# A change to a kernel

A Trainium2 kernel in raw Bass. Each change is traced through the code before it is run; then its result is given, and at the end why.

## The inputs

The reference program's inputs, by name, type and shape:

~~~text
L0_attn_x: float32 [4, 512, 128]
L0_attn_Wqa: float32 [128, 64]
L0_attn_Wqb: float32 [64, 128]
L0_attn_Wkva: float32 [128, 32]
L0_attn_Wkvb: float32 [32, 64]
L0_attn_Wout: float32 [128, 128]
L0_attn_bout: float32 [128]
L0_ffn_wi: float32 [512, 128]
L0_ffn_bi: float32 [512]
L0_ffn_wo: float32 [128, 512]
L0_ffn_bo: float32 [128]
L0_ffn_lora_A: float32 [8, 16, 128]
L0_ffn_lora_B: float32 [8, 512, 16]
L0_ffn_gate_w: float32 [8, 128]
L0_ffn_gate_b: float32 [8]
~~~

## The kernel

This version passes the check below. Parts that the changes do not touch are left out, as marked.

~~~python
from contextlib import ExitStack
import concourse.bass as bass
from concourse import mybir
ALU = mybir.AluOpType
ACT = mybir.ActivationFunctionType
AX = mybir.AxisListType
F32 = mybir.dt.float32
BF16 = mybir.dt.bfloat16
P = 128
LN_EPS = 1e-5
MASKED = -1e30
SLOTS = 8
MAX_ROW = 48
NPOS = 11
# ... lines 15 to 25 stand in the diff
def max_at(n, g, p):
    if p < MAX_UNITS - MAX_LEAD:
# ... lines 28 to 43 left out
def bass_preln_attention_moe_lora(nc: bass.Bass, x, w_q, w_kv, w_big, rows, tables, y):
    B, _, T, E = x.shape
    S = T * P
    D = 8
    H = E // D
    G = 4
    HG = H // G
    HK = H + G
    QL = w_q.shape[0]
    KVL = w_kv.shape[0]
    NE = 8
    R = P // NE
    FC = 4
    QKV = (HK + G) * D
    SCALE = float(D) ** -0.5
    assert S == 512 and E == P and HG == 4 and T == 4
    with ExitStack() as ctx:
        def sb(name, shape, dt=F32):
            return ctx.enter_context(nc.sbuf_tensor(name, shape, dt))
        def sem(name):
            return ctx.enter_context(nc.semaphore(name))
        wq_in = sb("wq_in", [QL, 2 * P])
        wkv_in = sb("wkv_in", [KVL, P + 2 * G * D])
        wbig = sb("wbig", [P, w_big.shape[1]])
        o = 0
# ... lines 69 to 76 stand in the diff
        bout_row, bo_row, gate_b_row = row_sb[:, 0:E], row_sb[:, E:2 * E], row_sb[:, 2 * E:2 * E + NE]
        tab_sb = sb("tab_sb", [P, 2 * T * D + NE])
        cos_t = tab_sb[:, 0:T * D].rearrange("p (t o d) -> p t o d", t=T, o=1)
        sin_t = tab_sb[:, T * D:2 * T * D].rearrange("p (t o d) -> p t o d", t=T, o=1)
        rank_row = tab_sb[:, 2 * T * D:2 * T * D + NE]
# ... lines 82 to 94 left out
        xn1_t = sb("xn1_t", [P, S])
# ... lines 96 to 98 left out
        rq = sb("rq", [P, T * H, D])
        rk = sb("rk", [P, T * G, D])
        rest_q = sb("rest_q", [P, T * H, D])
        rest_k = sb("rest_k", [P, T * G, D])
        q_parts = sb("q_parts", [P, T * H, SLOTS * D], BF16)
        k_parts = sb("k_parts", [P, T * G, 2, SLOTS * D], BF16)
        q_t = sb("q_t", [P, G, 2, S], BF16)
        k_t = sb("k_t", [P, G, 2, S], BF16)
        v_aug = sb("v_aug", [P, T, G, 32])
# ... lines 108 to 114 left out
        att = sb("att", [P, T, H, D])
        x_res = sb("x_res", [P, T, E])
        x_bias = sb("x_bias", [P, T, E])
        att_t = sb("att_t", [P, S])
        x1 = sb("x1", [P, T, E])
# ... lines 120 to 123 left out
        xn2 = sb("xn2", [P, T, E])
        xn2_t = sb("xn2_t", [P, S])
        logit = sb("logit", [P, T, NE])
        lmax = sb("lmax", [P, T])
# ... lines 128 to 138 stand in the diff
        hot_d = sb("hot_d", [P, T, NE])
        u = sb("u", [P, S])
        u1 = sb("u1", [P, T, NE, R])
        ud = sb("ud", [P, T, NE, R])
# ... lines 143 to 146 left out
        ffn = sb("ffn", [P, T, E])
# ... lines 148 to 150 left out
        sc_ps = ctx.enter_context(nc.psum_tensor("sc_ps", [P, 2, S], F32))
        pv_ps = ctx.enter_context(nc.psum_tensor("pv_ps", [P, S], F32))
# ... lines 153 to 158 stand in the diff
        tab_in = sem("tab_in")
        big_in = sem("big_in")
# ... lines 161 to 170 left out
        f_full = [sem("f_full0"), sem("f_full1")]
        passed = sem("passed")
        x1_done = sem("x1_done")
        logit_read = sem("logit_read")
        u_copied = sem("u_copied")
# ... lines 176 to 182 left out
        att_done = sem("att_done")
# ... lines 184 to 190 left out
        parts_done = sem("parts_done")
# ... lines 192 to 197 left out
        att_t_done = sem("att_t_done")
        stats2 = sem("stats2")
        rstd2_done = sem("rstd2_done")
        xn2_done = sem("xn2_done")
        xn2t_done = sem("xn2t_done")
# ... lines 203 to 209 left out
        ffn_done = sem("ffn_done")
        y_done = sem("y_done")
# ... lines 212 to 217 stand in the diff
        c_att = sem("c_att")
        c_ffn = sem("c_ffn")
        c_pool = sem("c_pool")
        c_pool2 = sem("c_pool2")
        HEAD_START = [(stats2, 1), (hid_done, FC), (ffn_done, 1), (y_done, 1), (y_out, 16)]
        block = ctx.enter_context(nc.Block())
        def a_jobs(first, last):
            jobs = []
            for g in range(G):
                if not (last and g >= 2):
                    jobs += [("q_t", g), ("k_t", g)]
                if g == 2 and not first:
# ... lines 230 to 232 left out
                if not (first and g == 0):
# ... lines 234 to 239 left out
        def a_index(b, name, g=0):
            if isinstance(b, int) and b < 0:
                return PRO_JOBS.index((name, g))
            if isinstance(b, int) and b == B:
                return a_index(B - 1, "out_t", 3) + 1 + LAST_JOBS.index((name, g))
            first, last = isinstance(b, int) and b == 0, isinstance(b, int) and b == B - 1
            k = a_jobs(first, last).index((name, g))
            if first:
                return len(PRO_JOBS) + k
            return (b - 1) * len(a_jobs(False, False)) + (len(PRO_JOBS) + len(a_jobs(True, False)) + k)
        def a_previous(b, name, g=0):
            if isinstance(b, int) and b < 0:
# ... lines 252 to 255 left out
            if isinstance(b, int) and b == B:
                k = LAST_JOBS.index((name, g))
                return [a_reader("out_t", 4 * B - 2), a_reader("out_t", 4 * B - 1), (ut_done, 2 * B - 1)][k]
            jobs = a_jobs(isinstance(b, int) and b == 0, isinstance(b, int) and b == B - 1)
            k = jobs.index((name, g))
            if k == 0:
                return a_reader("out_t", 4 * b - 2) if not isinstance(b, int) or b else a_reader("max_t", 0)
            before, at = jobs[k - 1]
            if before in ("u1_t", "ud_t"):
                return ut_done, 2 * b - 1 if before == "u1_t" else 2 * b
# ... lines 266 to 274 stand in the diff
            bank = f_bank(name)
            if name in F_PREP[bank]:
                ffns = 0 if isinstance(b, int) and b < 2 else b - 2
                preps, k = b, F_PREP[bank].index(name)
            else:
                ffns, k = b, F_FFN[bank].index(name)
                preps = min(b + 3, B) if isinstance(b, int) else b + 3
            return bank, len(F_FFN[bank]) * ffns + (len(F_PREP[bank]) * preps + k)
        def f_previous(b, name):
            bank = f_bank(name)
            if name in F_PREP[bank]:
                k = F_PREP[bank].index(name)
                if k > 0:
                    return [f_reader(b, F_PREP[bank][k - 1])]
                if isinstance(b, int) and b == 0:
                    return []
                if isinstance(b, int) and b == 1:
# ... lines 292 to 300 stand in the diff
            if name[0] == "c":
                if name[-1] == "+":
                    return hid_done, FC * (b + 1) + int(name[1]) + 1
# ... lines 304 to 310 stand in the diff
        def wait_apart(eng, semaphore, value):
            eng.wait_ge(semaphore, value)
            if not isinstance(value, int):
                eng.sem_inc(passed, 1)
        def rotation(t0, t1):
            both = raw[:, t0:t1, 0:HK * D].rearrange("p t (h d) -> p t h d", d=D)
            a, b, cos, sin = (v[:, t0:t1] for v in (rot_a, rot_b, cos_t, sin_t))
            n, h = t1 - t0, D // 2
            return [(a, both, cos.to_broadcast([P, n, HK, D])),
                    (b[:, :, :, 0:h], both[:, :, :, h:D], sin[:, :, :, 0:h].to_broadcast([P, n, HK, h])),
                    (b[:, :, :, h:D], both[:, :, :, 0:h], sin[:, :, :, h:D].to_broadcast([P, n, HK, h]))]
        def rotation_sums(t0, t1):
            return [(rq[:, t0 * H:t1 * H, :].rearrange("p (t h) d -> p t h d", h=H),
                     rot_a[:, t0:t1, 0:H, :], rot_b[:, t0:t1, 0:H, :]),
                    (rk[:, t0 * G:t1 * G, :].rearrange("p (t h) d -> p t h d", h=G),
                     rot_a[:, t0:t1, H:HK, :], rot_b[:, t0:t1, H:HK, :])]
        @block.sync
        def _(sp):
# ... lines 329 to 332 left out
            sp.dma_start(wbig[:, :], w_big).then_inc(big_in, 16)
            sp.dma_start(row_sb[:, :], rows.to_broadcast([P, 2 * E + NE])).then_inc(big_in, 16)
# ... lines 335 to 348 left out
            def step(b, first=False, last=False, load=True):
                for g in range(G):
# ... lines 351 to 354 left out
                    if not (last and g == 3):
                        max_rows(4 * b + g + 1, (g + 1) % G)
                    if g == 3 and not first:
# ... lines 358 to 360 left out
            step(0, first=True)
            with sp.Fori(1, B - 2) as b:
                step(b)
            step(B - 2, load=False)
            step(B - 1, last=True, load=False)
            store(B - 1)
            sp.wait_ge(y_out, 16 * (B + 1))
        @block.gpsimd
        def _(pool):
# ... lines 370 to 393 left out
            def rstd(stats, n, var, ve, out, chain, k, ready):
                wait_apart(pool, stats, n)
                nc.gpsimd.tensor_scalar(ve[:, :], var[:, :, 1], LN_EPS, None, ALU.add).then_inc(chain, 1)
                pool.wait_ge(chain, k)
# ... lines 398 to 408 stand in the diff
                for out, in0, in1 in rotation_sums(0, T):
                    last = nc.gpsimd.tensor_tensor(out, in0, in1, ALU.add)
                last.then_inc(rope_done, 1)
            def split_rests(b):
                pool.wait_ge(high_done, 2 * b + 1)
                nc.gpsimd.tensor_tensor(rest_q[:, :, :], rq[:, :, :], q_slots[:, :, 0, :], ALU.subtract)\
                  .then_inc(rest_done, 1)
                pool.wait_ge(high_done, 2 * b + 2)
                nc.gpsimd.tensor_tensor(rest_k[:, :, :], rk[:, :, :], k_slots[:, :, 0, 2, :], ALU.subtract)\
# ... lines 418 to 434 left out
            def add_out_bias(b):
# ... lines 436 to 438 left out
                nc.gpsimd.tensor_tensor(x_bias[:, :, :], x_res[:, :, :],
                                        bout_row.rearrange("p (o d) -> p o d", o=1).to_broadcast([P, T, E]),
                                        ALU.add).then_inc(bias_added, 1)
            def rstd2_of(b):
                rstd(stats2, b + 2, mv2, ve2, rstd2, c_pool2, b + 1, rstd2_done)
            def step(b, first=False, last=False):
                for g in range(G):
# ... lines 446 to 453 stand in the diff
                    if g == 0 and not first:
                        values(b, 3, 4)
                        add_out_bias(b - 1)
                    if g == 1 and not last:
                        split_rests(b + 1)
# ... lines 459 to 466 stand in the diff
            setup_others()
            pool.wait_ge(tab_in, 16)
            values(0, 0, 3)
            values(0, 3, 4)
            step(0, first=True)
            with pool.Fori(1, B - 1) as b:
                step(b)
            step(B - 1, last=True)
            add_out_bias(B - 1)
            rstd2_of(B - 1)
        @block.scalar
        def _(act):
            def a_read(b, name, g=0):
                act.wait_ge(a_full, a_index(b, name, g) + 1)
            def raw_copy(b, j):
                bank, k = f_use(b, f"qkv{j}")
                act.wait_ge(f_full[bank], k + 1)
# ... lines 484 to 486 left out
                nc.scalar.activation(raw[:, 2 * j:2 * j + 2, :],
                                     f_ps[:, bank, 0:2 * QKV].rearrange("p (t c) -> p t c", t=2), ACT.Copy)\
                  .then_inc(raw_done, 1)
            def k_t_copy(n, step, slot, g):
                a_read(step, "k_t", slot)
                wait_from(act, sc_full, EXP_UNITS * (n - 3))
                nc.scalar.activation(k_t[0:64, g, 0, :], a_bf[0:64, 0:S], ACT.Copy)
                nc.scalar.activation(k_t[64:P, g, 1, :], a_bf[64:P, 0:S], ACT.Copy).then_inc(kt_done, 1)
            def max_t_copy(n, step, slot):
                a_read(step, "max_t", slot)
                wait_from(act, max_rows_in, 32 * n)
                nc.scalar.activation(max_t[:, :, :], a_bf[0:6, :].rearrange("p (a q) -> p a q", a=2), ACT.Copy)\
# ... lines 499 to 504 left out
                  .then_inc(exp_done, 1)
            def o_copy(n):
# ... lines 507 to 512 stand in the diff
                nc.scalar.activation(out[:, :], f_ps[:, bank, :], ACT.Copy).then_inc(ready, 1)
            def a_copy(b, name, out):
                a_read(b + 1, name)
                nc.scalar.activation(out[:, :], a_ps[:, :], ACT.Copy).then_inc(ut_done, 1)
            def router_exp(b):
                act.wait_ge(logit_done, b + 1)
                nc.scalar.activation(ex[:, :, :], logit[:, :, :], ACT.Exp).then_inc(ex_done, 1)
            def relu(b, c):
                bank, k = f_use(b, f"c{c}")
                act.wait_ge(f_full[bank], k + 1)
                act.wait_ge(hid_done, FC * (b + 1))
# ... lines 524 to 535 stand in the diff
                    a_copy(b, "ud_t", ud_t)
                if (g, p) in RELU_AT:
                    relu(b, RELU_AT.index((g, p)))
            def step(b, first=False, last=False):
                for g in range(G):
                    n = 4 * b + g
# ... lines 542 to 548 stand in the diff
                        if g == 0 and p == 5 and not last:
                            f_copy(b + 1, "xn1_t", xn1_t, xn1t_done)
# ... lines 551 to 567 stand in the diff
            max_t_copy(0, -1, 0)
            act.wait_ge(big_in, 32)
            step(0, first=True)
            with act.Fori(1, B - 1) as b:
                step(b)
            step(B - 1, last=True)
            o_copy(4 * B - 1)
            for g in range(G):
                for p in range(NPOS):
                    ffn_task(B - 1, g, p)
        @block.vector
        def _(dve):
            def norm_stats(xs, st, mv, chain, k, ready):
# ... lines 581 to 586 left out
                last.then_inc(ready, 1)
            def normalise(xs, mv, rs, out, tiles, ready):
                for t in tiles:
                    last = nc.vector.tensor_scalar(out[:, t, :], xs[:, t, :], mv[:, t, 0:1], rs[:, t:t + 1],
                                                   ALU.subtract, ALU.mult)
                if t == T - 1:
                    last.then_inc(ready, 1)
# ... lines 594 to 600 left out
            def rotate_first(j):
                dve.wait_ge(raw_done, j + 1)
                dve.wait_ge(tab_in, 16)
                for out, in0, in1 in rotation(2 * j, 2 * j + 2):
                    last = nc.vector.tensor_tensor(out, in0, in1, ALU.mult)
                last.then_inc(c_rotate, 1)
                dve.wait_ge(c_rotate, j + 1)
                for out, in0, in1 in rotation_sums(2 * j, 2 * j + 2):
                    last = nc.vector.tensor_tensor(out, in0, in1, ALU.add)
                if j == 1:
                    last.then_inc(rope_done, 1)
# ... lines 612 to 625 stand in the diff
                dve.wait_ge(high_done, 2)
# ... lines 627 to 649 stand in the diff
                nc.vector.tensor_copy(q_t[:, g, :, :].rearrange("p a q -> p (a q)"), a_bf[:, :])\
                  .then_inc(qt_done, 1)
            def max_unit(n, g, k):
                t, h0, nh, width = max_place(k)
# ... lines 654 to 656 left out
                src = max_ps[:, (g + k) % 2, 0:nh * width].rearrange("p (h k) -> p h k", h=nh)
                nc.vector.tensor_reduce(neg_max[:, t, h0:h0 + nh], src, AX.X, ALU.max, negate=True)\
                  .then_inc(max_done, 1)
            def split_max(n):
# ... lines 661 to 664 left out
                nc.vector.tensor_tensor(max_rest[:, :, :], neg_max[:, :, :], max_parts[:, :, :, 0], ALU.subtract)\
# ... lines 666 to 669 left out
                nc.vector.tensor_tensor(max_parts[:, :, :, 2], max_rest[:, :, :], max_parts[:, :, :, 1], ALU.subtract)\
                  .then_inc(max_parts_done, 1)
            def normalise_att(n, b, step, slot, g):
                dve.wait_ge(a_full, a_index(step, "out_t", slot) + 1)
                v = a_ps[:, :].rearrange("p (t h d) -> p t h d", t=T, h=HG)
                nc.vector.reciprocal(rcp[:, :, :], v[:, :, :, D]).then_inc(c_att, 1)
                dve.wait_ge(c_att, n + 1)
                if g == 0:
                    wait_from(dve, att_t_done, b)
                nc.vector.tensor_tensor(att[:, :, HG * g:HG * g + HG, :], v[:, :, :, 0:D],
                                        rcp[:, :, :].rearrange("p t (h o) -> p t h o", o=1)
                                        .to_broadcast([P, T, HG, D]), ALU.mult).then_inc(att_done, 1)
            def att_t_copy(b):
                bank, k = f_use(b, "att_t")
                dve.wait_ge(f_full[bank], k + 1)
                nc.vector.tensor_copy(att_t[:, :], f_ps[:, bank, :]).then_inc(att_t_done, 1)
            def residual(b):
                bank, k = f_use(b, "x1")
                dve.wait_ge(f_full[bank], k + 1)
                dve.wait_ge(bias_added, b + 1)
                dve.wait_ge(y_done, b + 1)
                nc.vector.tensor_tensor(x1[:, :, :], f_ps[:, bank, :].rearrange("p (t d) -> p t d", t=T),
                                        x_bias[:, :, :], ALU.add).then_inc(x1_done, 1)
            def stats2_of(b):
                dve.wait_ge(x1_done, b + 1)
                norm_stats(x1, st2, mv2, c_ffn, (ROUTER_CHAIN + 1) * b + 1, stats2)
            def normalise2(b, half):
                dve.wait_ge(rstd2_done, b + 1)
# ... lines 698 to 714 stand in the diff
                linked(b, 1)
                nc.vector.tensor_tensor(logit[:, :, :], logit[:, :, :], over(lmax), ALU.subtract)\
# ... lines 717 to 750 stand in the diff
                if expert == 0:
                    linked(b, 6)
                else:
                    dve.wait_ge(hot_done, b + 1)
                out, hot = ((u1, hot1), (ud, hot_d))[expert]
                nc.vector.tensor_tensor(out[:, :, :, :], u[:, :].rearrange("p (t e r) -> p t e r", t=T, e=NE),
                                        hot[:, :, :].rearrange("p t (e o) -> p t e o", o=1)
                                        .to_broadcast([P, T, NE, R]), ALU.mult).then_inc(u_done, 1)
            def hidden(b, c):
                bank, k = f_use(b, f"c{c}+")
                dve.wait_ge(f_full[bank], k + 1)
                nc.vector.scalar_tensor_tensor(out=hid[:, c, :], in0=f_ps[:, bank, :], scalar=neg_bi[:, c:c + 1],
                                               in1=relu1[:, c, :], op0=ALU.max, op1=ALU.add).then_inc(hid_done, 1)
            def add_out_const(b):
                bank, k = f_use(b, "ffn")
                dve.wait_ge(f_full[bank], k + 1)
                nc.vector.tensor_tensor(ffn[:, :, :], f_ps[:, bank, :].rearrange("p (t d) -> p t d", t=T),
                                        out_const[:, :].rearrange("p (o d) -> p o d", o=1).to_broadcast([P, T, E]),
                                        ALU.add).then_inc(ffn_done, 1)
            def output(b):
                dve.wait_ge(ffn_done, b + 2)
                dve.wait_ge(y_out, 16 * (b + 1))
                for t in range(T):
                    last = nc.vector.scalar_tensor_tensor(out=y_sb[:, t, :], in0=ffn[:, t, :], scalar=gate[:, t:t + 1],
# ... lines 775 to 789 stand in the diff
                    task(b, *args)
                if (g, p) in HIDDEN_AT:
                    hidden(b, HIDDEN_AT.index((g, p)))
# ... lines 793 to 796 left out
            def step(b, first=False, last=False):
                for g in range(G):
                    n = 4 * b + g
                    for p in range(NPOS):
# ... lines 801 to 807 left out
                        if p == 0 and not (last and g >= 2):
                            q_t_copy(n + 2, b, g, (g + 2) % G)
                        if p == (9 if g else 5) and not (first and g == 0):
                            normalise_att(n - 1, b if g else b - 1, b, g, (g - 1) % G)
                        if not last and (g, p) in PREP_AT:
                            task, *args = PREP_AT[g, p]
# ... lines 814 to 822 stand in the diff
            nc.vector.memset(q_parts[:, :, MAX_ROW:], 0.0)
            nc.vector.memset(k_parts[:, :, :, MAX_ROW:MAX_ROW + 3], 1.0)
# ... lines 825 to 838 left out
            nc.vector.tensor_scalar(neg_bi[:, :], bi, -1.0, None, ALU.mult)
            dve.wait_ge(const_ps, 1)
            nc.vector.scalar_tensor_tensor(out=out_const[:, :], in0=bo_row, scalar=2.0, in1=max_ps[:, 1, 0:E],
                                           op0=ALU.mult, op1=ALU.add).then_inc(const_done, 1)
# ... lines 843 to 849 left out
            step(0, first=True)
            with dve.Fori(1, B - 1) as b:
                step(b)
            step(B - 1, last=True)
            normalise_att(4 * B - 1, B - 1, B, 0, 3)
            for g in range(G):
                for p in range(NPOS):
                    ffn_task(B - 1, g, p)
        @block.tensor
        def _(pe):
            def a_write(step, name, g=0):
                wait_from(pe, *a_previous(step, name, g))
            def f_write(b, name):
                for semaphore, value in f_previous(b, name):
                    pe.wait_ge(semaphore, value)
                return f_bank(name)
            def project(b, j):
                bank = f_write(b, f"qkv{j}")
                pe.wait_ge(xn1t_done, b + 1)
                for i in range(2):
                    t = 2 * j + i
                    last = nc.tensor.matmul(f_ps[:, bank, i * QKV:(i + 1) * QKV], xn1_t[:, t * P:(t + 1) * P], wqkv[:, :],
                                            start=True, stop=True)
                last.then_inc(f_full[bank], 1)
            def xn1_transpose(b):
                f_transpose(b, "xn1_t", lambda t: xn1[:, t, :], xn1_done, b + 1)
# ... lines 876 to 881 stand in the diff
                        last = nc.tensor.transpose(a_bf[:, pp * S + t * P:pp * S + (t + 1) * P],
                                                   q_parts[:, h:h + 2, :].rearrange("p h r -> p (h r)"), ident_b[:, :])
# ... lines 884 to 890 stand in the diff
                last.then_inc(a_full, 1)
            def max_unit(n, g, k):
                t, h0, nh, width = max_place(k)
# ... lines 894 to 897 left out
                bank = max_ps[:, (g + k) % 2, 0:nh * width].rearrange("p (h k) -> p h k", h=nh)
                for i in range(nh):
                    h = h0 + i
                    nc.tensor.matmul(bank[:, i, :], q_t[:, g, h // 2, t * P:(t + 1) * P], k_t[:, g, h % 2, 0:width],
                                     start=i == 0, stop=False, skip_group_check=True)
                nc.tensor.matmul(bank[:, :, width - P:width], ident_b[:, :], mask_b[:, 0:nh, :],
# ... lines 904 to 921 left out
            def weigh_values(n, b, g, k):
                j = (0, 1, 3, 2)[k]
                if k == 0:
                    wait_from(pe, o_copied, n)
                    pe.wait_ge(v_done, 2 * b + (2 if g == G - 1 else 1))
# ... lines 927 to 940 left out
            def f_transpose(b, name, src, ready, value):
                bank = f_write(b, name)
                pe.wait_ge(ready, value)
# ... lines 944 to 954 stand in the diff
                a_write(b + 1, name)
                pe.wait_ge(u_done, ready)
# ... lines 957 to 960 left out
            def base(b, c):
                bank = f_write(b, f"c{c}")
                nc.tensor.matmul(f_ps[:, bank, :], wi_t[:, c, :], xn2_t[:, :], start=True, stop=False, skip_group_check=True)
            def first_expert(b, c):
                bank = f_bank(f"c{c}")
                pe.wait_ge(ut_done, 2 * b + 1)
                nc.tensor.matmul(f_ps[:, bank, :], lb_t[:, c, :], u1_t[:, :], start=False, stop=False,
                                 skip_group_check=True).then_inc(f_full[bank], 1)
            def second_expert(b, c):
                bank = f_write(b, f"c{c}+")
                pe.wait_ge(ut_done, 2 * b + 2)
                nc.tensor.matmul(f_ps[:, bank, :], lb_t[:, c, :], ud_t[:, :], start=False, stop=True,
                                 skip_group_check=True).then_inc(f_full[bank], 1)
            def down(b, t):
                if t == 0:
                    f_write(b, "ffn")
                    pe.wait_ge(hid_done, FC * (b + 2))
                bank, _ = f_use(b, "ffn")
                for c in range(FC):
                    last = nc.tensor.matmul(f_ps[:, bank, t * P:(t + 1) * P], hid[:, c, t * P:(t + 1) * P],
                                            wo_t[:, c, :], start=c == 0, stop=c == FC - 1)
# ... lines 982 to 999 stand in the diff
                        base(b, c)
                    if (g, p) == FIRST_AT[c]:
                        first_expert(b, c)
                    if (g, p) == SECOND_AT[c]:
# ... lines 1004 to 1006 left out
            def step(b, first=False, last=False):
                for g in range(G):
                    n = 4 * b + g
                    for p in range(NPOS):
                        if p == (9 if g else 5) and not (first and g == 0):
# ... lines 1012 to 1017 left out
                        if p < T and not (first and g == 0):
                            weigh_values(n - 1, b if g else b - 1, (g - 1) % G, p)
# ... lines 1020 to 1026 stand in the diff
                        if g == 0 and not last:
                            if p == 4:
# ... lines 1029 to 1033 left out
                        if not first:
# ... lines 1035 to 1045 left out
            for c in range(FC):
                last = nc.tensor.matmul(max_ps[:, 1, 0:E], bi[:, c:c + 1].to_broadcast([P, P]), wo_t[:, c, :],
# ... lines 1048 to 1064 left out
            step(0, first=True)
            with pe.Fori(1, B - 1) as b:
                step(b)
            step(B - 1, last=True)
            for k in range(T):
                weigh_values(4 * B - 1, B - 1, G - 1, k)
            out_transpose(4 * B - 1, B, 0)
            for g in range(G):
                for p in range(NPOS):
                    ffn_task(B - 1, g, p)
def kernel(**inputs):
# ... lines 1076 to 1080 left out
    B, S, E = x.shape
    T = S // P
    G, D = 4, 8
    H = E // D
    NE, R, _ = w["L0_ffn_lora_A"].shape
    F = w["L0_ffn_wi"].shape[0]
    FC = F // P
    halves = np.array([2 * i + c for c in range(2) for i in range(D // 2)])
    q_cols = np.concatenate([h * D + halves for h in range(H)])
    k_cols = np.concatenate([(g * D + halves) * 2 for g in range(G)])
    v_cols = np.arange(G * D) * 2 + 1
# ... lines 1092 to 1097 left out
    rank = np.tile(np.arange(NE, 0, -1, dtype=np.float32), (P, 1))
# ... lines 1099 to 1121 left out
~~~

## The check

Each version is built for the chip and then run in the instruction-level simulator with its race detector on. The run must end, and the outputs must be finite and agree with the reference within bounds. A version can fail by a data race, a semaphore race, a deadlock, NaN or inf, wrong values, a read of memory that it has not written, or a refusal by the build. The simulator fills memory that was never written with NaN and refuses most reads of bytes that still belong to an earlier tile. The race detector takes semaphore waits and drains, with what follows from them, as order. Queue order serves between TensorE's matmuls and transposes, except in the row-tile case below; on another engine it does not order a compute instruction's write after an earlier compute instruction's read, whatever the distance. It also counts as data races, when nothing orders them, two engines on one PSUM bank and 32-partition quadrant, reads included; two matmuls from different row tiles of one tiling mode into one bank and quadrant; and two Pool instructions in which different Q7 cores both read or both write the same 16 partitions, the cores being counted from each operand's start partition. A wait on an engine's compute instruction covers its earlier compute instructions. Most reads of SBUF or PSUM bytes last written under another tensor's name are refused, padding included.

## Change 1, to the kernel above

~~~diff
--- before.py
+++ after.py
@@ -15,11 +15,11 @@
 MAX_UNITS = 11
 EXP_UNITS = 10
 MAX_LEAD = 6
-BASE_AT = [(1, 8), (1, 9), (2, 9), (2, 10)]
+BASE_AT = [(1, 8), (1, 7), (2, 9), (2, 10)]
 FIRST_AT = [(2, 4), (2, 5), (2, 9), (2, 10)]
 RELU_AT = [(2, 5), (2, 6), (2, 10), (3, 0)]
-SECOND_AT = [(2, 7), (2, 7), (3, 0), (3, 1)]
-HIDDEN_AT = [(2, 8), (2, 9), (3, 1), (3, 2)]
+SECOND_AT = [(2, 6), (2, 7), (3, 0), (3, 1)]
+HIDDEN_AT = [(2, 7), (2, 8), (3, 1), (3, 2)]
 DOWN_AT = [(3, 3), (3, 4), (3, 5), (3, 6)]
 SETUP_IDENT = 3
 SETUP = 9
@@ -69,8 +69,7 @@
         wi_t = wbig[:, o:o + FC * P].rearrange("p (c f) -> p c f", c=FC); o += FC * P
         lb_t = wbig[:, o:o + FC * P].rearrange("p (c f) -> p c f", c=FC); o += FC * P
         wo_t = wbig[:, o:o + FC * P].rearrange("p (c d) -> p c d", c=FC); o += FC * P
-        la_t = wbig[:, o:o + P]; o += P
-        gate_t = wbig[:, o:o + NE]; o += NE
+        la_gate_t = wbig[:, o:o + P + NE]; o += P + NE
         wout = wbig[:, o:o + P]; o += P
         bi = wbig[:, o:o + FC]; o += FC
         row_sb = sb("row_sb", [P, 2 * E + NE])
@@ -128,11 +127,10 @@
         ex = sb("ex", [P, T, NE])
         esum = sb("esum", [P, T])
         ersum = sb("ersum", [P, T])
-        top1 = sb("top1", [P, T])
-        top2 = sb("top2", [P, T])
+        best = sb("best", [P, T, NE])
         tsum = sb("tsum", [P, T])
         gate = sb("gate", [P, T])
-        tie = sb("tie", [P, T, NE])
+        tie = sb("tie", [P, T, 2, NE])
         tmax = sb("tmax", [P, T])
         hot1 = sb("hot1", [P, T, NE])
         hot2 = sb("hot2", [P, T, NE])
@@ -153,6 +151,7 @@
         a_ps = ctx.enter_context(nc.psum_tensor("a_ps", [P, S], F32))
         f_ps = ctx.enter_context(nc.psum_tensor("f_ps", [P, 2, S], F32))
         a_bf = a_ps[:, :].bitcast(BF16)
+        router_ps = f_ps[:, :, 0:2 * (P + NE)].rearrange("p k (t c) -> p k t c", t=2)
         q_slots = q_parts[:, :, :].rearrange("p r (s d) -> p r s d", d=D)
         k_slots = k_parts[:, :, :, :].rearrange("p r e (s d) -> p r e s d", d=D)
         small_in = sem("small_in")
@@ -212,6 +211,7 @@
         high_done = sem("high_done")
         rest_done = sem("rest_done")
         mid_done = sem("mid_done")
+        repeated = sem("repeated")
         c_prep = sem("c_prep")
         c_rotate = sem("c_rotate")
         c_max = sem("c_max")
@@ -266,9 +266,9 @@
             return a_reader(before, 4 * b + at + {"q_t": 2, "k_t": 2, "out_t": -1, "max_t": 1}[before])
         def a_reader(name, group):
             return {"q_t": qt_done, "k_t": kt_done, "out_t": att_done, "max_t": maxt_done}[name], group + 1
-        F_PREP = [["xn1_t", "qkv1"], ["qkv0"]]
-        F_FFN = [["x1", "xn2_t", "logit", "c0", "c0+", "c2", "c2+"],
-                 ["att_t", "u", "c1", "c1+", "c3", "c3+", "ffn"]]
+        F_PREP = [["xn1_t", "qkv0", "qkv1"], []]
+        F_FFN = [["xn2_t", "router0", "c0", "c0+", "c2", "c2+"],
+                 ["att_t", "x1", "router1", "c1", "c1+", "c3", "c3+", "ffn"]]
         def f_bank(name):
             return 0 if name in F_PREP[0] + F_FFN[0] else 1
         def f_use(b, name):
@@ -292,9 +292,11 @@
                     return [f_reader(0, F_PREP[bank][-1])]
                 return [f_reader(b - 1, F_PREP[bank][-1]), f_reader(b - 3, F_FFN[bank][-1])]
             k = F_FFN[bank].index(name)
+            if k > 0 and F_FFN[bank][k - 1][0] == "r":
+                return [(u_copied, b + 1), (logit_read, b + 1)]
             if k > 0:
                 return [f_reader(b, F_FFN[bank][k - 1])]
-            if isinstance(b, int) and b + 2 >= B:
+            if not F_PREP[bank] or isinstance(b, int) and b + 2 >= B:
                 return [f_reader(b - 1, F_FFN[bank][-1])]
             return [f_reader(b + 2, F_PREP[bank][-1])]
         def f_reader(b, name):
@@ -304,7 +306,7 @@
                 return relu_done, FC * b + int(name[1]) + 1
             return {"xn1_t": (xn1t_done, b + 1), "qkv0": (raw_done, 2 * b + 1), "qkv1": (raw_done, 2 * b + 2),
                     "att_t": (att_t_done, b + 1), "x1": (x1_done, b + 1), "xn2_t": (xn2t_done, b + 1),
-                    "u": (u_copied, b + 1), "logit": (logit_read, b + 1), "ffn": (ffn_done, b + 2)}[name]
+                    "ffn": (ffn_done, b + 2)}[name]
         def wait_from(eng, semaphore, value):
             if not (isinstance(value, int) and value <= 0):
                 eng.wait_ge(semaphore, value)
@@ -398,11 +400,12 @@
                 nc.gpsimd.tensor_tensor(out[:, :], ve[:, :], neg_half[:, :], ALU.pow).then_inc(ready, 1)
             def rstd1_of(b):
                 rstd(stats1, b + 1, mv1, ve1, rstd1, c_pool, 2 * b if not isinstance(b, int) or b else 1, rstd1_done)
-            def rotate_products(b):
+            def rotate_products(b, k0, k1):
                 pool.wait_ge(raw_done, 2 * b + 2)
-                for out, in0, in1 in rotation(0, T):
+                for out, in0, in1 in rotation(0, T)[k0:k1]:
                     last = nc.gpsimd.tensor_tensor(out, in0, in1, ALU.mult)
-                last.then_inc(c_pool, 1)
+                if k1 == 3:
+                    last.then_inc(c_pool, 1)
             def rotate_sums(b):
                 pool.wait_ge(c_pool, 2 * b + 1)
                 pool.wait_ge(parts_done, 2 * b)
@@ -446,8 +449,6 @@
                     n = 4 * b + g
                     if g == 0 and not last:
                         rstd1_of(b + 1)
-                    if g == 1 and not first:
-                        rstd2_of(b - 1)
                     if g == 1 and not last:
                         rotate_sums(b + 1)
                     clear_later_keys(n, g, 0)
@@ -459,8 +460,12 @@
                     clear_later_keys(n, g, 1)
                     clear_later_keys(n, g, 2)
                     if g == 0 and not last:
-                        rotate_products(b + 1)
+                        rotate_products(b + 1, 0, 1)
+                    if g == 0 and not first:
+                        rstd2_of(b - 1)
                     clear_later_keys(n, g, 3)
+                    if g == 0 and not last:
+                        rotate_products(b + 1, 1, 3)
                     if g == 3 and not last:
                         values(b + 1, 0, 3)
             rstd1_of(0)
@@ -507,6 +512,21 @@
                 act.wait_ge(pv_full, n + 1)
                 wait_from(act, att_done, n)
                 nc.scalar.activation(o_sb[:, :], pv_ps[:, :], ACT.Copy).then_inc(o_copied, 1)
+            def u_copy(b):
+                for name in ("router0", "router1"):
+                    bank, k = f_use(b, name)
+                    act.wait_ge(f_full[bank], k + 1)
+                nc.scalar.activation(u[:, :].rearrange("p (k t r) -> p k t r", k=2, t=2), router_ps[:, :, :, 0:P], ACT.Copy)\
+                  .then_inc(u_copied, 1)
+            def repeat_high_q(b):
+                act.wait_ge(high_done, 2 * b + 1)
+                nc.scalar.activation(q_slots[:, :, 1:3, :], q_slots[:, :, 0:1, :].to_broadcast([P, T * H, 2, D]), ACT.Copy)
+            def repeat_mid_q(b):
+                act.wait_ge(mid_done, 2 * b + 1)
+                nc.scalar.activation(q_slots[:, :, 5, :], q_slots[:, :, 3, :], ACT.Copy).then_inc(repeated, 1)
+            def repeat_k(b):
+                act.wait_ge(parts_done, 2 * b + 2)
+                nc.scalar.activation(k_slots[:, :, 1, 0:6, :], k_slots[:, :, 0, 0:6, :], ACT.Copy).then_inc(repeated, 1)
             def f_copy(b, name, out, ready):
                 bank, k = f_use(b, name)
                 act.wait_ge(f_full[bank], k + 1)
@@ -524,12 +544,12 @@
                 nc.scalar.activation(relu1[:, c, :], f_ps[:, bank, :], ACT.Relu, bias=bi[:, c:c + 1])\
                   .then_inc(relu_done, 1)
             def ffn_task(b, g, p):
-                if (g, p) == (1, 4):
+                if (g, p) == (1, 3):
                     f_copy(b, "xn2_t", xn2_t, xn2t_done)
-                if (g, p) == (1, 7):
+                if (g, p) == (1, 6):
                     router_exp(b)
-                if (g, p) == (1, 6):
-                    f_copy(b, "u", u, u_copied)
+                if (g, p) == (1, 5):
+                    u_copy(b)
                 if (g, p) == (2, 3):
                     a_copy(b, "u1_t", u1_t)
                 if (g, p) == (2, 5):
@@ -542,7 +562,7 @@
                     for p in range(NPOS):
                         if p == (7 if g or first else 8) and not (last and g == 3):
                             max_t_copy(n + 1, b, g)
-                        if p == 2 and not (last and g >= 2):
+                        if p == (2 if g else 3) and not (last and g >= 2):
                             k_t_copy(n + 2, b, g, (g + 2) % G)
                         if p < EXP_UNITS:
                             exp_unit(n, g, p)
@@ -551,17 +571,23 @@
                         if p == 4 and not (first and g == 0):
                             o_copy(n - 1)
                         if g == 0 and not last:
-                            if p == 7:
+                            if p == 6:
                                 raw_copy(b + 1, 0)
                             if p == 8:
                                 raw_copy(b + 1, 1)
+                        if not last and (g, p) in REPEAT_AT:
+                            REPEAT_AT[g, p](b + 1)
                         if not first:
                             ffn_task(b - 1, g, p)
+            REPEAT_AT = {(1, 5): repeat_high_q, (1, 8): repeat_mid_q, (1, 10): repeat_k}
             act.wait_ge(wqkv_ps, 1)
             nc.scalar.activation(wqkv[:, :], max_ps[:, 0, 0:QKV], ACT.Copy).then_inc(wqkv_done, 1)
             f_copy(0, "xn1_t", xn1_t, xn1t_done)
             raw_copy(0, 0)
             raw_copy(0, 1)
+            repeat_high_q(0)
+            repeat_mid_q(0)
+            repeat_k(0)
             act.wait_ge(cleared, 1)
             k_t_copy(0, -1, 0, 0)
             k_t_copy(1, -1, 1, 1)
@@ -612,14 +638,11 @@
             def high_q(b):
                 dve.wait_ge(rope_done, b + 1)
                 wait_from(dve, qt_done, 4 * b)
-                nc.vector.tensor_copy(q_slots[:, :, 0:3, :], rq[:, :, :].rearrange("p r (o d) -> p r o d", o=1)
-                                      .to_broadcast([P, T * H, 3, D])).then_inc(high_done, 1)
+                nc.vector.tensor_copy(q_slots[:, :, 0, :], rq[:, :, :]).then_inc(high_done, 1)
             def high_k(b):
                 wait_from(dve, kt_done, 4 * b)
-                for e in range(2):
-                    last = nc.vector.tensor_copy(k_slots[:, :, e, 2:5, :], rk[:, :, :].rearrange("p r (o d) -> p r o d", o=1)
-                                                 .to_broadcast([P, T * G, 3, D]))
-                last.then_inc(high_done, 1)
+                nc.vector.tensor_copy(k_slots[:, :, 0, 2:5, :], rk[:, :, :].rearrange("p r (o d) -> p r o d", o=1)
+                                      .to_broadcast([P, T * G, 3, D])).then_inc(high_done, 1)
             def rests_first():
                 dve.wait_ge(high_done, 1)
                 nc.vector.tensor_tensor(rest_q[:, :, :], rq[:, :, :], q_slots[:, :, 0, :], ALU.subtract).then_inc(rest_done, 1)
@@ -627,23 +650,19 @@
                 nc.vector.tensor_tensor(rest_k[:, :, :], rk[:, :, :], k_slots[:, :, 0, 2, :], ALU.subtract).then_inc(rest_done, 1)
             def mid_q(b):
                 dve.wait_ge(rest_done, 2 * b + 1)
-                nc.vector.tensor_copy(q_slots[:, :, 3:6:2, :], rest_q[:, :, :].rearrange("p r (o d) -> p r o d", o=1)
-                                      .to_broadcast([P, T * H, 2, D])).then_inc(mid_done, 1)
+                nc.vector.tensor_copy(q_slots[:, :, 3, :], rest_q[:, :, :]).then_inc(mid_done, 1)
             def mid_k(b):
                 dve.wait_ge(rest_done, 2 * b + 2)
-                for e in range(2):
-                    last = nc.vector.tensor_copy(k_slots[:, :, e, 0:6:5, :], rest_k[:, :, :].rearrange("p r (o d) -> p r o d", o=1)
-                                                 .to_broadcast([P, T * G, 2, D]))
-                last.then_inc(mid_done, 1)
+                nc.vector.tensor_copy(k_slots[:, :, 0, 0:6:5, :], rest_k[:, :, :].rearrange("p r (o d) -> p r o d", o=1)
+                                      .to_broadcast([P, T * G, 2, D])).then_inc(mid_done, 1)
             def low_q(b):
                 dve.wait_ge(mid_done, 2 * b + 1)
                 nc.vector.tensor_tensor(q_slots[:, :, 4, :], rest_q[:, :, :], q_slots[:, :, 3, :], ALU.subtract)\
                   .then_inc(parts_done, 1)
             def low_k(b):
                 dve.wait_ge(mid_done, 2 * b + 2)
-                for e in range(2):
-                    last = nc.vector.tensor_tensor(k_slots[:, :, e, 1, :], rest_k[:, :, :], k_slots[:, :, e, 0, :], ALU.subtract)
-                last.then_inc(parts_done, 1)
+                nc.vector.tensor_tensor(k_slots[:, :, 0, 1, :], rest_k[:, :, :], k_slots[:, :, 0, 0, :], ALU.subtract)\
+                  .then_inc(parts_done, 1)
             def q_t_copy(n, step, slot, g):
                 dve.wait_ge(a_full, a_index(step, "q_t", slot) + 1)
                 wait_from(dve, sc_full, EXP_UNITS * (n - 3))
@@ -698,17 +717,19 @@
                 normalise(x1, mv2, rstd2, xn2, range(2 * half, 2 * half + 2), xn2_done)
             def over(a):
                 return a[:, :].rearrange("p (t o) -> p t o", o=1).to_broadcast([P, T, NE])
-            ROUTER_CHAIN = 13
+            ROUTER_CHAIN = 9
             def linked(b, i):
                 dve.wait_ge(c_ffn, (ROUTER_CHAIN + 1) * b + (i + 1))
             def link(ins):
                 ins.then_inc(c_ffn, 1)
-            rank = rank_row.rearrange("p (o e) -> p o e", o=1).to_broadcast([P, T, NE])
+            rank = rank_row.rearrange("p (o e) -> p o e", o=1).to_broadcast([P, 2 * T, NE])
+            tie1, tie2 = tie[:, :, 0, :], tie[:, :, 1, :]
             def router_logits(b):
-                bank, k = f_use(b, "logit")
-                dve.wait_ge(f_full[bank], k + 1)
-                nc.vector.tensor_tensor(logit[:, :, :], f_ps[:, bank, 0:T * NE].rearrange("p (t e) -> p t e", t=T),
-                                        gate_b_row.rearrange("p (o e) -> p o e", o=1).to_broadcast([P, T, NE]),
+                for name in ("router0", "router1"):
+                    bank, k = f_use(b, name)
+                    dve.wait_ge(f_full[bank], k + 1)
+                nc.vector.tensor_tensor(logit[:, :, :].rearrange("p (k t) e -> p k t e", k=2), router_ps[:, :, :, P:P + NE],
+                                        gate_b_row.rearrange("p (k t e) -> p k t e", k=1, t=1).to_broadcast([P, 2, 2, NE]),
                                         ALU.add).then_inc(logit_read, 1)
                 dve.wait_ge(logit_read, b + 1)
                 link(nc.vector.tensor_reduce(lmax[:, :], logit[:, :, :], AX.X, ALU.max))
@@ -717,34 +738,37 @@
                   .then_inc(logit_done, 1)
             def router_best(b):
                 dve.wait_ge(ex_done, b + 1)
-                link(nc.vector.tensor_reduce(top1[:, :], ex[:, :, :], AX.X, ALU.max))
                 nc.vector.tensor_reduce(esum[:, :], ex[:, :, :], AX.X, ALU.add)
+                for t in range(T):
+                    last = nc.vector.max(out=best[:, t, :], in_=ex[:, t, :])
+                link(last)
+            def router_ties(b):
                 linked(b, 2)
-                link(nc.vector.tensor_tensor(tie[:, :, :], ex[:, :, :], over(top1), ALU.is_equal))
-            def router_ties(b, i):
-                linked(b, i)
-                link(nc.vector.tensor_tensor(tie[:, :, :], tie[:, :, :], rank, ALU.mult))
-                linked(b, i + 1)
-                link(nc.vector.tensor_reduce(tmax[:, :], tie[:, :, :], AX.X, ALU.max))
+                link(nc.vector.tensor_tensor(tie[:, :, :, :],
+                                             ex[:, :, :].rearrange("p t (o e) -> p t o e", o=1).to_broadcast([P, T, 2, NE]),
+                                             best[:, :, 0:2].rearrange("p t (k o) -> p t k o", o=1)
+                                             .to_broadcast([P, T, 2, NE]), ALU.is_equal))
+                nc.vector.tensor_tensor(tsum[:, :], best[:, :, 0], best[:, :, 1], ALU.add)
+                linked(b, 3)
+                both = tie[:, :, :, :].rearrange("p t k e -> p (t k) e")
+                link(nc.vector.tensor_tensor(both, both, rank, ALU.mult))
             def router_first(b):
+                linked(b, 4)
+                link(nc.vector.tensor_reduce(tmax[:, :], tie1, AX.X, ALU.max))
+                nc.vector.reciprocal(ersum[:, :], esum[:, :])
                 linked(b, 5)
-                link(nc.vector.tensor_tensor(hot1[:, :, :], tie[:, :, :], over(tmax), ALU.is_equal))
-                nc.vector.reciprocal(ersum[:, :], esum[:, :])
+                link(nc.vector.tensor_tensor(hot1[:, :, :], tie1, over(tmax), ALU.is_equal))
             def router_others(b):
                 linked(b, 6)
-                link(nc.vector.scalar_tensor_tensor(out=ex[:, :, :], in0=hot1[:, :, :], scalar=-2.0,
-                                                    in1=ex[:, :, :], op0=ALU.mult, op1=ALU.add))
+                link(nc.vector.scalar_tensor_tensor(out=tie2, in0=hot1[:, :, :], scalar=-2.0 * NE, in1=tie2,
+                                                    op0=ALU.mult, op1=ALU.add))
+                nc.vector.tensor_tensor(gate[:, :], tsum[:, :], ersum[:, :], ALU.mult)
                 linked(b, 7)
-                link(nc.vector.tensor_reduce(top2[:, :], ex[:, :, :], AX.X, ALU.max))
-            def router_next(b):
+                link(nc.vector.tensor_reduce(tmax[:, :], tie2, AX.X, ALU.max))
+            def router_second(b):
                 linked(b, 8)
-                link(nc.vector.tensor_tensor(tie[:, :, :], ex[:, :, :], over(top2), ALU.is_equal))
-                link(nc.vector.tensor_tensor(tsum[:, :], top1[:, :], top2[:, :], ALU.add))
-            def router_second(b):
-                linked(b, 12)
-                link(nc.vector.tensor_tensor(hot2[:, :, :], tie[:, :, :], over(tmax), ALU.is_equal))
-                nc.vector.tensor_tensor(gate[:, :], tsum[:, :], ersum[:, :], ALU.mult)
-                linked(b, 13)
+                link(nc.vector.tensor_tensor(hot2[:, :, :], tie2, over(tmax), ALU.is_equal))
+                linked(b, 9)
                 nc.vector.tensor_tensor(hot_d[:, :, :], hot2[:, :, :], hot1[:, :, :], ALU.subtract).then_inc(hot_done, 1)
             def low_rank(b, expert):
                 dve.wait_ge(u_copied, b + 1)
@@ -775,15 +799,15 @@
                                                           in1=x1[:, t, :], op0=ALU.mult, op1=ALU.add)
                 last.then_inc(y_done, 1)
             def ffn_task(b, g, p):
-                if (g, p) == (0, 8):
+                if (g, p) == (0, 7):
                     att_t_copy(b)
+                if (g, p) == (0, 9):
+                    residual(b)
                 if (g, p) == (0, 10):
-                    residual(b)
-                if (g, p) == (1, 0):
                     stats2_of(b)
+                if (g, p) == (1, 1):
+                    normalise2(b, 0)
                 if (g, p) == (1, 2):
-                    normalise2(b, 0)
-                if (g, p) == (1, 3):
                     normalise2(b, 1)
                 if (g, p) in ROUTER_AT:
                     task, *args = ROUTER_AT[g, p]
@@ -814,9 +838,9 @@
                             task(b + 1, *args)
                         if not first:
                             ffn_task(b - 1, g, p)
-            ROUTER_AT = {(1, 7): [router_logits], (1, 8): [router_best], (1, 9): [router_ties, 3], (1, 10): [router_first],
-                         (2, 0): [low_rank, 0], (2, 1): [router_others], (2, 2): [router_next],
-                         (2, 3): [router_ties, 10], (2, 4): [router_second], (2, 5): [low_rank, 1]}
+            ROUTER_AT = {(1, 6): [router_logits], (1, 7): [router_best], (1, 8): [router_ties], (1, 9): [router_first],
+                         (1, 10): [low_rank, 0], (2, 0): [router_others], (2, 1): [router_second],
+                         (2, 2): [low_rank, 1]}
             PREP_AT = {(0, 2): [normalise1, 0], (0, 3): [normalise1, 1], (1, 4): [high_q], (1, 6): [high_k],
                        (1, 7): [mid_q], (1, 8): [mid_k], (1, 9): [low_q], (1, 10): [low_k]}
             stats1_of(0)
@@ -876,6 +900,7 @@
             def q_transpose(b, step, slot, g):
                 a_write(step, "q_t", slot)
                 pe.wait_ge(parts_done, 2 * b + 1)
+                pe.wait_ge(repeated, 2 * b + 1)
                 for pp in range(2):
                     for t in range(T):
                         h = t * H + HG * g + 2 * pp
@@ -884,7 +909,7 @@
                 last.then_inc(a_full, 1)
             def k_transpose(b, step, slot, g):
                 a_write(step, "k_t", slot)
-                pe.wait_ge(parts_done, 2 * b + 2)
+                pe.wait_ge(repeated, 2 * b + 2)
                 for t in range(T):
                     last = nc.tensor.transpose(a_bf[:, t * P:(t + 1) * P],
                                                k_parts[:, t * G + g, :, :].rearrange("p e r -> p (e r)"), ident_b[:, :])
@@ -944,11 +969,12 @@
                 for t in range(T):
                     last = nc.tensor.transpose(f_ps[:, bank, t * P:(t + 1) * P], src(t), ident_f[:, :])
                 last.then_inc(f_full[bank], 1)
-            def token_major(b, name, lhs, rhs, width, ready, value):
+            def token_major(b, name, lhs, rhs, tiles, ready, value):
                 bank = f_write(b, name)
                 pe.wait_ge(ready, value)
-                for t in range(T):
-                    last = nc.tensor.matmul(f_ps[:, bank, t * width:(t + 1) * width], lhs[:, t * P:(t + 1) * P], rhs,
+                width = rhs.shape[1]
+                for i, t in enumerate(tiles):
+                    last = nc.tensor.matmul(f_ps[:, bank, i * width:(i + 1) * width], lhs[:, t * P:(t + 1) * P], rhs,
                                             start=True, stop=True)
                 last.then_inc(f_full[bank], 1)
             def u_transpose(b, name, src, ready):
@@ -982,18 +1008,18 @@
                 if t == T - 1:
                     last.then_inc(f_full[bank], 1)
             def ffn_task(b, g, p):
+                if (g, p) == (0, 6):
+                    f_transpose(b, "att_t", lambda t: att[:, t, :, :].rearrange("p h d -> p (h d)"), att_done, 4 * (b + 1))
                 if (g, p) == (0, 8):
-                    f_transpose(b, "att_t", lambda t: att[:, t, :, :].rearrange("p h d -> p (h d)"), att_done, 4 * (b + 1))
-                if (g, p) == (0, 9):
-                    token_major(b, "x1", att_t, wout, P, att_t_done, b + 1)
+                    token_major(b, "x1", att_t, wout, range(T), att_t_done, b + 1)
+                if (g, p) == (1, 3):
+                    f_transpose(b, "xn2_t", lambda t: xn2[:, t, :], xn2_done, b + 1)
                 if (g, p) == (1, 4):
-                    f_transpose(b, "xn2_t", lambda t: xn2[:, t, :], xn2_done, b + 1)
-                if (g, p) == (1, 5):
-                    token_major(b, "logit", xn2_t, gate_t, NE, xn2t_done, b + 1)
-                    token_major(b, "u", xn2_t, la_t, P, xn2t_done, b + 1)
+                    token_major(b, "router0", xn2_t, la_gate_t, range(0, 2), xn2t_done, b + 1)
+                    token_major(b, "router1", xn2_t, la_gate_t, range(2, T), xn2t_done, b + 1)
                 if (g, p) == (2, 2):
                     u_transpose(b, "u1_t", u1, 2 * b + 1)
-                if (g, p) == (2, 5):
+                if (g, p) == (2, 4):
                     u_transpose(b, "ud_t", ud, 2 * b + 2)
                 for c in range(FC):
                     if (g, p) == BASE_AT[c]:
@@ -1020,7 +1046,7 @@
                         if not (last and g >= 2):
                             if p == 0:
                                 q_transpose(b + (g >= 2), b, g, (g + 2) % G)
-                            if p == 1:
+                            if p == (1 if g else 2):
                                 k_transpose(b + (g >= 2), b, g, (g + 2) % G)
                         if p == (6 if g or first else 7) and not (last and g == 3):
                             max_transpose(n + 1, b, g)
~~~

### Trace

1. Hunks, in order.
- Constants: base c1 moves to (1,7), second c0 to (2,6), hidden c0 and c1 to (2,7) and (2,8).
- `la_gate_t`: one slice, 136 columns wide.
- `best` [P,4,8] is new; `tie` becomes [P,4,2,8].
- `router_ps`: a view of both f_ps banks, columns 0:272.
- New semaphore `repeated`.
- F lists: bank 0 takes all prep jobs, x1 moves to bank 1, router0 and router1 are new.
- `f_previous` and `f_reader` are adapted.
- Pool: `rotate_products` is split and `rstd2_of` moves.
- ACT: `u_copy`, three repeat copies, new positions.
- DVE: fewer slot copies, a router chain of 9, new positions.
- PE: waits on `repeated`, `token_major` over tiles, new positions.

2. f_full counts. Bank 0 increments per b: xn1_t, qkv0, qkv1 (3 prep), and xn2_t, router0, c0, c0+, c2, c2+ (6 ffn). These match the list lengths used by `f_use`. Bank 1: att_t, x1, router1, c1, c1+, c3, c3+, ffn, which is 8, with 0 prep.
- Bank 0 order: prep 0, prep 1 (step 0), prep 2 (step 1, g=0), ffn 0 (from (1,3)). xn2_t(0) has index 6·0+3·3+0=9, and nine increments precede it.
- Prep 3 has index 6·1+9=15, which agrees.
- Moving x1 off bank 0 leaves only prep jobs on that bank in g=0.

3. f_previous.
- qkv1 now follows qkv0 in one bank and waits `raw_done` 2b+1. ACT's `raw_copy(b+1,0)` at p=6 gives it. The PE positions of `project` are left out.
- att_t(b) waits `ffn_done` b+1. HEAD_START supplies 1 for b=0.
- x1 waits `att_t_done`.
- router0 waits `xn2t_done`, and router1 waits `x1_done`.
- c0 and c1 follow an "r" name and wait `u_copied` and `logit_read`.
- base c1 at PE (1,7) needs ACT `u_copy` (1,5) and DVE `router_logits` (1,6). The `f_full` waits of both need only PE (1,4), so these waits close no cycle here.

4. Readers of `router_ps`. PE writes router0 into bank 0, columns 0:136 and 136:272, and router1 likewise into bank 1. That is 1088 bytes, inside one 2 KiB bank. Each job ends with `last.then_inc(f_full[bank], 1)`. There are two readers:
- ACT `u_copy`: `act.wait_ge(f_full[bank], k + 1)` for both names, then `activation(u..., router_ps[:, :, :, 0:P], ACT.Copy).then_inc(u_copied, 1)`.
- DVE `router_logits`: `dve.wait_ge(f_full[bank], k + 1)` for both names, then `tensor_tensor(logit..., router_ps[:, :, :, P:P + NE], ...).then_inc(logit_read, 1)`.

For b=0 both wait f_full0 ≥ 11 (index 9+1=10) and f_full1 ≥ 3 (index 2). Both read banks 0 and 1 on all 128 partitions, at disjoint columns. Before the change, "logit" sat in bank 0 with DVE as reader and "u" in bank 1 with ACT as reader, so each of these two results had one reader.

5. Is the DVE read ordered after the ACT read? `router_logits` has no wait on `u_copied`. Among the DVE waits around it in step 1 are these:
- `high_k` at (1,6) waits `kt_done`, from ACT's copy at p=2.
- `q_t_copy` waits at p=0.
- `normalise_att` waits at p=9.
- `mid_q` comes at (1,7), after the read.
- `low_rank` waits `u_copied`, but at (1,10).

The max units (lines 654 to 656, left out) read max_ps filled by PE. An indirect path would need an instruction of another engine that waits on the increment of `u_copy` or on a later ACT increment. In ACT's p loop, `u_copy` is last at (1,5), after `exp_unit(n,g,5)`. The first later ACT increment is the `exp_done` of unit 6 at (1,6). PE can wait for that only later, to refill a score bank at about unit 8, well after what DVE consumes at (1,6). PE's own wait on `u_copied` is base c1 at (1,7). No printed line orders ACT before DVE.

6. Is the ACT read ordered after the DVE read? `u_copy` waits only f_full. ACT's first wait on this chain is `act.wait_ge(logit_done, b + 1)` in `router_exp` at (1,6), which comes after `u_copy`. `repeat_high_q` at (1,5) waits `high_done` from DVE (1,4), which is before `router_logits`. Neither direction has an edge. The Trainium skill, page "PSUM — Partial Sum Buffer", states that a ScalarE read and a VectorE read on one bank and quadrant collide even at disjoint columns. The check counts the same pair as a data race, reads included. It first occurs in step 1, group 1, for b=0.

7. Repeat copies, which start in the prologue and so come earlier.
- `repeat_high_q` reads slot 0 after `high_done` 2b+1 and writes slots 1:3.
- `repeat_mid_q` reads slot 3 after `mid_done` 2b+1, writes slot 5 and increments `repeated` to 2b+1. That wait covers the earlier copy.
- `q_transpose` waits `parts_done` 2b+1 and `repeated` 2b+1.
- `repeat_k` waits `parts_done` 2b+2, which covers the high, mid and low k writes on DVE. It writes e=1, slots 0:6, and gives 2b+2, which `k_transpose` waits for.
- Overwriting the previous b: the ACT writes follow `high_done`, and `high_q` waits `qt_done` 4b. `high_k` waits `kt_done` 4b ahead of `repeat_k`.
- In the prologue the repeats precede `k_t_copy`, whose transposes need them, so the direction is right.
- In-loop, ACT (1,10) waits `low_k` at DVE (1,10), and PE needs it at (2,1).
- The memset of columns 48 onward does not overlap slots 0:6, which are columns 0:48.

8. Router chain. Links: stats (1 in chain base), lmax is 1, best 2, is_equal 3, rank product 4, tmax 5, hot1 6, tie2 7, tmax 8, hot2 9. That is nine links, and `linked(b, i)` waits 10b+i+1.
- `tsum` and `ersum` are covered by later link waits before `gate` reads them.
- The second `tmax` write follows `linked(b, 7)`, which covers hot1's read.
- With equal top values, tie2 equals tie1. Subtracting 16 at hot1 removes the first expert, so the next one wins.
- `vector.max` on an 8-wide row gives eight outputs, which fits `best[:, t, :]`.
- `hot_d` follows link 9.

9. Pool and remaining positions.
- `rstd2_of(b-1)` in g=0 waits `stats2` from DVE (0,10), before `clear_later_keys(n,g,3)`. DVE (0,7) to (0,10) depends on PE (0,6) and (0,8). These need `att_done` from DVE (0,5) and `bias_added` from earlier in Pool's g=0. `clear_later_keys` is left out, so a cycle through it is not shown.
- `c_pool` still increments once, on the k1==3 part.
- `ud_t` transposes at PE (2,4) after `u_done` from DVE (2,2). ACT copies it at (2,5), and second c0 at (2,6) waits `relu_done` from ACT (2,5).
- Token order in `u` and `logit` is (k t), which gives tiles 0,1 from bank 0 and 2,3 from bank 1, matching PE.

10. Weighing. The counts and the new repeat copies close. A Pool deadlock is only a remote possibility. The unordered ACT and DVE reads of both f_ps banks are structural and appear on every trip from step 1. The version is expected to fail with a PSUM bank data race between `u_copy` and `router_logits`.

Verdict before the run: it fails with a data race (chance of passing: 9 in 100).

### Result

The version failed with a data race.

~~~text
PsumBankConflict: PSUM bank conflict (core 0): DVE READ(f_ps) and the earlier Activation READ(f_ps) both use PSUM bank 6, partitions 0-31, and nothing orders them: the earlier instruction is Activation instruction #102 and engine DVE is only synchronized with Activation instructions through #97.
Prior Instruction I-747 : ACT Activation wait:S[f_full1]>=R[Activation_tmp_744] out=[dt.float32@u_set:[[512, 128], [1, 512]]] in=[dt.float32@f_ps_set:[[1024, 128], [512, 2], [136, 2], [1, 128]], 0, 1, 0] func=ActivationFunctionType.Copy  update:S[u_copied]++1
Current Instruction I-1621 : DVE TensorTensor wait:S[f_full1]>=R[DVE_tmp_1618] out=[dt.float32@logit_set:[[32, 128], [1, 32]]] in=[dt.float32@f_ps_set+128:[[1024, 128], [512, 2], [136, 2], [1, 8]], dt.float32@row_sb_set+256:[[264, 128], [0, 2], [0, 2], [1, 8]]] op=AluOpType.add  update:S[logit_read]++1
~~~

## Trying a fix

Steps 4 to 6 found this. Activation instruction I-747 is `u_copy` and DVE instruction I-1621 is `router_logits`; DVE knows Activation only through #97, not #102. A repair can order the reads. Waiting on `u_copied` in `router_logits` fits, since `u_copy` comes one position earlier.

~~~diff
--- before.py
+++ after.py
@@ -729,4 +729,5 @@
                     bank, k = f_use(b, name)
                     dve.wait_ge(f_full[bank], k + 1)
+                dve.wait_ge(u_copied, b + 1)
                 nc.vector.tensor_tensor(logit[:, :, :].rearrange("p (k t) e -> p k t e", k=2), router_ps[:, :, :, P:P + NE],
                                         gate_b_row.rearrange("p (k t e) -> p k t e", k=1, t=1).to_broadcast([P, 2, 2, NE]),
~~~

For each b, `u_copy` raises `u_copied` to b+1 on completion, so the added wait puts the DVE read after the Activation read in both banks. `u_copy` at (1,5) needs no result of `router_logits` at (1,6), so no printed cycle forms. The next PE writes already wait for both readers, and no count changes. The remaining risk is a cycle through left-out score or max lines, or a later fault that the bank conflict hid; both look less likely than a pass. Chance of passing: 84 in 100.

The patched version passed the check.

The run confirms that the added wait orders the two reads and opens no deadlock in the simulator; the patched version was not run on a chip. The patch cures the fault with one edge. It gives up the overlap of the two reads: the logit read, and the router chain behind it, now start after `u_copy` completes. The merged matmuls, the repeat copies and the new positions all stay, but no run tested any of them alone.

## Why change 1 failed

The deciding rule comes from the check and from the Trainium skill, page "PSUM — Partial Sum Buffer": two engines may not touch one bank and quadrant at once, reads at disjoint columns included. In the original kernel `"logit"` sat in bank 0 and `"u"` in bank 1, one reader each. If the reads overlapped on a chip, that page says that `PSUM_COLLISION` is raised and that colliding readers mostly get wrong data (not run on a chip).

The trace in hindsight. The forecast before the first run was right, and by the real cause; steps 4 to 6 decided it. Step 5 lists `normalise_att` at p=9 among the DVE waits around the read without marking it as after: in group 1 that comes after (1,6), and group 0's is at p=5, which does not change the finding. Step 5 also rested on left-out max-unit lines and on a guess about when PE waits for `exp_done`; the message settles that no such path ordered these reads. Step 9 reads as if the PE jobs at (0,6) and (0,8) needed `bias_added`; it is DVE's `residual` at (0,9) that waits for it. Steps 3 and 9 leaned on left-out `project` positions and `clear_later_keys`. The patched version leaves those lines unchanged and passes in the simulator, which removes the Pool deadlock doubt there. The trace named no second fault, and the run showed none.

To carry over. When matmul outputs are merged into shared PSUM banks, list every engine that reads each bank and check that ScalarE and VectorE readers of the same bank and quadrant are ordered by semaphore waits, directly or through another engine. A common wait on the producer does not order them, and disjoint columns do not help.
